# A change to a kernel

A Trainium2 kernel in raw Bass. Each change is traced through the code before it is run; then its result is given, and at the end why.

## The inputs

From the reference program:

~~~python
kernel_name = 'mk_flamingo_gated_d1_seqx_r4_56dd21'
~~~

The reference program's inputs, by name, type and shape:

~~~text
x: float32 [4, 512, 256]
ctx_768: float32 [4, 1601, 192]
g_xattn: float32 [1]
g_ffn: float32 [1]
L0_xattn_Wq: float32 [256, 256]
L0_xattn_bq: float32 [256]
L0_xattn_Wk: float32 [192, 256]
L0_xattn_bk: float32 [256]
L0_xattn_Wv: float32 [192, 256]
L0_xattn_bv: float32 [256]
L0_xattn_W1: float32 [256, 512]
L0_xattn_b1: float32 [512]
L0_xattn_W2: float32 [512, 256]
L0_xattn_b2: float32 [256]
L0_ffn_Wg_s: float32 [512, 256]
L0_ffn_Wu_s: float32 [512, 256]
L0_ffn_Wd_s: float32 [256, 512]
L0_ffn_Wg: float32 [8, 512, 256]
L0_ffn_Wu: float32 [8, 512, 256]
L0_ffn_Wd: float32 [8, 256, 512]
L0_ffn_Wr: float32 [8, 256]
L0_ffn_rb: float32 [8]
~~~

## The kernel

This version passes the check below. Parts that the changes do not touch are left out, as marked.

~~~python
from contextlib import ExitStack
import numpy as np
import concourse.bass as bass
from concourse import mybir
ALU = mybir.AluOpType
ACT = mybir.ActivationFunctionType
AX = mybir.AxisListType
F32 = mybir.dt.float32
F32R = mybir.dt.float32r
I32 = mybir.dt.int32
U32 = mybir.dt.uint32
P = 128
B, N, D = 4, 512, 256
M, C = 1601, 192
H, HD = 16, 16
F1 = 512
E = 8
DMA_RING = 4096
EPS = 1e-5
SCALE = HD ** -0.5
NT = N // P
# ... lines 22 to 28 stand in the diff
FK = F2 // P
TOP = 2
NBLK = (TOP * B * N - E) // P + E
NXB = 4
EARLY = 9
SLOTS = TOP * B * N
COMBINED = 4
# ... lines 36 to 38 left out
LAST = slice(TT - NT, TT)
# ... lines 40 to 44 left out
NR = 3
# ... lines 46 to 49 left out
ROWS = 64
VW = HD + 1
# ... lines 52 to 56 left out
    at = COMBINED * (i - (EARLY + NBLK + 3))
    return range(at, at + COMBINED) if 0 <= at < TT else range(0)
def ends():
    done = []
    for i in range(TT + NBLK + 2):
        t = tile_of(i - 2) if i >= 2 else None
        if t is not None and t in [c for j in range(i) for c in combines(j)]:
            done.append((t, "y_out", i - 1))
        done += [(t, "combined", t + 1) for t in combines(i) if t < EARLY or t + NBLK + 2 <= i]
    return done
def key_rows(mt):
    return min(P, M - mt * P)
def schedule():
# ... lines 70 to 78 left out
    def v_jobs(b):
        return [("V", b, g) for g in range(VJOBS)]
    chunks = [[] for _ in range(UNITS * MT)]
    ahead = []
    for u in range(1, UNITS):
        start = MT * (u - 1) - LEAD
        for n, chunk in enumerate(scores(u)):
# ... lines 86 to 91 left out
    for u in range(UNITS):
        b, hg = divmod(u, 4)
        at = {mt: others[MT * u + mt] for mt in range(MT)}
# ... lines 95 to 98 left out
        if hg == 0 and b > 0:
            for dt in range(2):
                at[4 + dt].append(("OT", b - 1, dt))
            for f, mt in enumerate((7, 8, 9, 11)):
                at[mt].append(("W1", b - 1, f))
            at[12].append(("W2", b - 1, 0))
        if hg == 1 and b > 0:
            at[0].append(("W2", b - 1, 1))
        if hg == 1 and b + 1 < B:
# ... lines 108 to 110 left out
        if hg == 2 and b + 1 < B:
            for mt, job in zip((0, 1, 3, 5, 6, 7, 8, 9, 11, 12), k_jobs(b + 1)[5:] + v_jobs(b + 1)):
                at[mt].append(job)
        if u == UNITS - 1:
            for n in range(B - 1):
# ... lines 116 to 121 left out
    parts = [k[6:7], k[7:8], q[1:2]] + [[("V", 0, g, i)] for g in range(VJOBS) for i in range(min(2, MT - 2 * g))]
    for n, pair in enumerate(scores(0)):
        early.append(pair)
        if n % 2 == 1 or n > 9:
            early += parts.pop(0) if parts else []
    for part in parts:
        early += part
    early += [("MX", 0)] + ahead
    b = B - 1
    last = ([("SUM", UNITS - 1), ("OT", b, 0), ("OT", b, 1)] + [("W1", b, f) for f in range(F1 // P)] +
            [("W2", b, 0), ("W2", b, 1)])
    return first, early, [(m // MT, m % MT, chunks[m], others[m]) for m in range(UNITS * MT)], last
def build(nc, I, O):
    with ExitStack() as whole:
        def kept(name, shape):
            return whole.enter_context(nc.sbuf_tensor(name, shape, F32))
        x1 = kept("x1", [P, TT, D])
        stats, mv = kept("stats", [P, TT, 6]), kept("mv", [P, TT, 2])
        veps, power, rstd = kept("veps", [P, TT]), kept("power", [P, TT]), kept("rstd", [P, TT])
        tg = kept("tg", [P, 2])
        ident = kept("ident", [P, P])
# ... lines 143 to 148 stand in the diff
        wgu_s = cold[:, 0:4 * F2].rearrange("p (k n) -> p k n", k=2)
        wd_s = cold[:, 4 * F2:4 * F2 + FK * D].rearrange("p (k n) -> p k n", k=FK)
# ... lines 151 to 157 stand in the diff
        rows = slice(k * P, (k + 1) * P)
        sp.dma_start(gu[:, k, 0:F2], I["WgT"][e, rows, :]).then_inc(done, 16)
        sp.dma_start(gu[:, k, F2:2 * F2], I["WuT"][e, rows, :]).then_inc(done, 16)
    sp.dma_start(down, I["WdT"][e].rearrange("(k p) n -> p k n", p=P)).then_inc(done, 16)
def rstd_on_pool(nc, pool, tiles, mv, veps, rstd, power, ready, at, done, before):
    n = tiles.stop - tiles.start
    pool.wait_ge(ready, at)
    nc.gpsimd.tensor_scalar(veps[:, tiles], mv[:, tiles, 1], EPS, None, ALU.add).then_inc(done, 1)
# ... lines 166 to 172 stand in the diff
                      if item[0] != "S" and (item[0] != "V" or item[3] == 0)]
    order = before + [job for _, _, _, jobs in steps for job in jobs] + last_jobs
    place = {job: n for n, job in enumerate(order)}
    pairs = [item for item in early if item[0] == "S"] + [pair for _, _, chunk, _ in steps for pair in chunk]
    pair_at = {pair: n for n, pair in enumerate(pairs)}
    ring = list(before)
    for u, mt, _, jobs in steps:
# ... lines 180 to 182 left out
    ring_at = {user: n for n, user in enumerate(ring)}
    def bank(user):
        return ring_at[user] % NR
# ... lines 186 to 188 left out
    by_act = [job for job in order if job[0] in ("XT", "V", "OT", "W1")]
    by_dve = [job for job in order if job[0] not in ("XT", "V", "OT", "W1")]
    leading = [job for job in order if job[0] in ("Q", "K")]
    freed = {job: n + 1 for jobs in (by_act, by_dve) for n, job in enumerate(jobs)}
    hi_count = {job: n + 1 for n, job in enumerate(leading)}
    def count(job):
        return place[job] + 1
    with ExitStack() as ctx:
        def sb(name, shape, dt=F32):
            return ctx.enter_context(nc.sbuf_tensor(name, shape, dt))
        def sem(name):
            return ctx.enter_context(nc.semaphore(name))
        s_ps = ctx.enter_context(nc.psum_tensor("s_ps", [P, NSP, 2, 512], F32))
        ring_ps = ctx.enter_context(nc.psum_tensor("ring_ps", [P, NR, 512], F32))
# ... lines 203 to 215 stand in the diff
        kc = parts[:, 4 * N:4 * (N + MP)].rearrange("p (t c n) -> p t c n", t=2, c=2).bitcast(F32R)
        vp = sb("vp", [P, 2, MT, H, VW])
        kst = [sb(f"kst{i}", [P, 2, MP], F32R) for i in range(NKB)]
        qst = [sb(f"qst{i}", [P, 2, N], F32R) for i in range(NKB)]
        warm = sb("warm", [P, TT])
        mpart = sb("mpart", [P, 2, 2, NT, 4])
        mx = sb("mx", [P, 4, NT])
# ... lines 223 to 225 left out
        rden = sb("rden", [P, NT, 4])
        onT = sb("onT", [P, NT, H, HD])
        onc = sb("onc", [P, 2, N])
        h1 = sb("h1", [P, F1 // P, N])
        gb2 = sb("gb2", [P, D])
        x_loaded, w_loaded = [sem(f"x_loaded{b}") for b in range(B)], sem("w_loaded")
        qk_loaded = sem("qk_loaded")
# ... lines 233 to 239 stand in the diff
        hi_ready = sem("hi_ready")
        xn_ready = sem("xn_ready")
        s_full, s_free = sem("s_full"), sem("s_free")
        job_full, free_act, free_dve = sem("job_full"), sem("free_act"), sem("free_dve")
        dve_part = sem("dve_part")
        stack_loaded = [sem(f"stack_loaded{i}") for i in range(NKB)]
        row_loaded = [sem(f"row_loaded{i}") for i in range(NKB)]
        mx_ready = sem("mx_ready")
        st_full, exp_done, pv_done, pv_free = sem("st_full"), sem("exp_done"), sem("pv_done"), sem("pv_free")
        xn2_ready = sem("xn2_ready")
        ws_loaded = sem("ws_loaded")
        stats_ready, stats2_ready = sem("stats_ready"), sem("stats2_ready")
# ... lines 252 to 258 stand in the diff
        block = ctx.enter_context(nc.Block())
        @block.sync
        def _(sp):
            def load_x(b):
# ... lines 263 to 274 stand in the diff
            for dst, r0, r1 in ((c0, 0, P), (c1, P, C)):
# ... lines 276 to 283 stand in the diff
                                 ).then_inc(half_loaded, 16)
                sp.wait_ge(free_dve, freed["Q", 0, 0])
                for c, part in ((0, 0), (1, 0), (2, 1)):
                    sp.dma_start(qst[0][c:P:4].bitcast(F32), qc[0:64, 0, part, :].bitcast(F32)
                                 ).then_inc(half_loaded, 16)
                sp.wait_ge(free_dve, freed["K", 0, 0, 3])
                for c, part in ((0, 0), (1, 1), (2, 0)):
                    sp.dma_start(kst[0][c:P:4, :, rest].bitcast(F32), kc[0:64, 0, part, rest].bitcast(F32)
                                 ).then_inc(stack_loaded[0], 16)
            def load_stacks(u):
                b, hg = divmod(u, 4)
                sp.wait_ge(free_dve, max(freed["K", b, hg // 2, 3], freed["Q", b, hg // 2]))
                if u >= NKB:
                    sp.wait_ge(st_full, 4 * MT * (u - NKB + 1))
                rows, dt = slice(64 * (hg % 2), 64 * (hg % 2) + 64), hg // 2
                for c, k_part, q_part in ((0, 0, 0), (1, 1, 0), (2, 0, 1)):
                    sp.dma_start(kst[u % NKB][c:P:4].bitcast(F32), kc[rows, dt, k_part, :].bitcast(F32)
                                 ).then_inc(stack_loaded[u % NKB], 16)
                    sp.dma_start(qst[u % NKB][c:P:4].bitcast(F32), qc[rows, dt, q_part, :].bitcast(F32)
                                 ).then_inc(stack_loaded[u % NKB], 16)
            def load_rows(u):
                sp.wait_ge(free_dve, freed["MX", u])
                sp.dma_start(qst[u % NKB][ROWS - 1:P:ROWS].rearrange("j p n -> j (p n)").bitcast(F32),
                             mneg[:].bitcast(F32)).then_inc(row_loaded[u % NKB], 16)
            sp.wait_ge(pool_ready, 3)
# ... lines 309 to 313 left out
            for b in range(2, B):
                load_x(b)
            for u in range(UNITS):
                b, hg = divmod(u, 4)
# ... lines 318 to 321 left out
                else:
                    sp.wait_ge(xn2_ready, NT * (B - 1))
                    sp.dma_start(rows_dram[0:LAST.start * P, :].rearrange("(t p) d -> p t d", p=P),
                                 xn2[:, 0:LAST.start, :]).then_inc(rows_stored, 16)
                if hg == 2 and b + 2 < B:
                    load_ctx(b + 2)
                if u == UNITS - 2:
                    sp.wait_ge(job_full, count(("V", B - 1, VJOBS - 1)))
                    load_expert(sp, I, E, wgu_s, wd_s, ws_loaded)
            sp.wait_ge(rows_stored, 16)
            sp.wait_ge(ws_loaded, 80)
        @block.gpsimd
        def _(pool):
            nc.gpsimd.memset(power[:], -0.5)
            nc.gpsimd.memset(ident[:], 0.0).then_inc(pool_ready, 1)
            pool.wait_ge(pool_ready, 1)
            nc.gpsimd.affine_select(out=ident[:], in_=ident[:], compare_op=ALU.not_equal, fill=1.0, base=0,
# ... lines 339 to 345 left out
            def make_rstd(b):
                rstd_on_pool(nc, pool, slice(b * NT, (b + 1) * NT), mv, veps, rstd, power, var_ready, first_at[b],
                             rstd_ready, 2 * b)
            def normalise(b):
                pool.wait_ge(rstd_ready, 2 * (b + 1))
                pool.wait_ge(job_full, count(("XT", b - 1, 1)))
                for t in range(NT):
                    i = b * NT + t
                    nc.gpsimd.tensor_scalar(xn[:, t, :], x1[:, i, :], mv[:, i, 0:1], rstd[:, i:i + 1],
                                            ALU.subtract, ALU.mult).then_inc(xn_ready, 1)
            def add_bias(b):
                pool.wait_ge(xn_ready, NT * (b + 1))
                pool.wait_ge(var_ready, first_at[b])
                for i in range(b * NT, (b + 1) * NT):
                    nc.gpsimd.tensor_tensor(x1[:, i, :], x1[:, i, :], gb2[:], ALU.add).then_inc(biased, 1)
            def second_norm(b):
                tiles = range(b * NT, (b + 1) * NT)
                rstd_on_pool(nc, pool, slice(b * NT, (b + 1) * NT), mv, veps, rstd, power, var_ready, second_at[b],
                             rstd_ready, 2 * (B + b))
                pool.wait_ge(rstd_ready, 2 * (B + b + 1))
                for t in tiles:
                    nc.gpsimd.tensor_scalar(xn2[:, t, :], x1[:, t, :], mv[:, t, 0:1], rstd[:, t:t + 1],
                                            ALU.subtract, ALU.mult).then_inc(xn2_ready, 1)
            make_rstd(0)
            pool.wait_ge(tanh_done, 1)
            pool.wait_ge(w_loaded, 16 * W_LOADS)
            nc.gpsimd.tensor_scalar(gb2[:], b2[:], tg[:, 0:1], None, ALU.mult).then_inc(gated, 1)
            pool.wait_ge(gated, 1)
            add_bias(0)
# ... lines 375 to 382 stand in the diff
                    add_bias(b + 2)
                if u == UNITS - 3:
                    for v in range(UNITS - NKB, UNITS):
                        pool.wait_ge(stack_loaded[v % NKB], stacks(v))
                    for done in range(B - 2):
                        second_norm(done)
                if u == UNITS - 2:
                    second_norm(B - 2)
# ... lines 391 to 404 stand in the diff
                             (b2[:], I["b2"].partition_broadcast(P)),
                             (gates[:, 0:1], I["g_xattn"].partition_broadcast(P)),
                             (gates[:, 1:2], I["g_ffn"].partition_broadcast(P)),
                             (wr[:], I["WrT"].rearrange("(k p) e -> p k e", p=P)),
                             (rb[:], I["rb"].partition_broadcast(P))):
                act.dma_start(dst, src).then_inc(w_loaded, 16)
            act.wait_ge(qk_loaded, 16 * QK_LOADS)
            nc.scalar.activation(warm[:], power[:], ACT.Identity)
            def take_pv(u):
                act.wait_ge(pv_done, MT * (u + 1))
                if u > 0:
                    act.wait_ge(job_full, count(("SUM", u - 1)))
                nc.scalar.activation(osb[:], pv_ps[:], ACT.Copy).then_inc(pv_free, 1)
            def take(job):
                kind, b = job[0], job[1]
                slot = ring_ps[:, bank(job)]
                if kind == "Q":
                    dt = job[2]
                    if dt == 0 and b > 0:
                        u = 4 * b - 1
                        act.wait_ge(stack_loaded[u % NKB], stacks(u))
                    act.wait_ge(job_full, count(job))
                    nc.scalar.activation(qc[:, dt, 0, :], slot, ACT.Identity, bias=bq[:, dt:dt + 1]
                                         ).then_inc(hi_ready, 1)
# ... lines 429 to 435 stand in the diff
                        act.wait_ge(job_full, count(("Q", b - 1, 1)))
                    act.wait_ge(job_full, count(job))
                    nc.scalar.activation(xnT[:, job[2], :], slot, ACT.Copy).then_inc(free_act, 1)
                elif kind == "V":
                    _, b, g = job
                    mts = min(2, MT - 2 * g)
                    w = key_rows(2 * g + mts - 1)
                    if b >= 2 and g == 0:
                        act.wait_ge(pv_done, 4 * MT * (b - 1))
                    act.wait_ge(job_full, count(job))
                    nc.scalar.activation(vp[0:w, b % 2, 2 * g:2 * g + mts, :, 0:HD],
                                         slot[0:w, 0:mts * D].rearrange("p (m h d) -> p m h d", h=H, d=HD), ACT.Copy
                                         ).then_inc(free_act, 1)
                elif kind == "OT":
# ... lines 450 to 456 stand in the diff
                        act.wait_ge(job_full, count(("W2", b - 1, 1)))
                    act.wait_ge(job_full, count(job))
                    nc.scalar.activation(h1[:, f, :], slot, ACT.Relu, bias=b1[:, f:f + 1]).then_inc(free_act, 1)
            for job in first:
                take(job)
            for job in before[len(first):]:
                take(job)
            act.wait_ge(w_loaded, 16 * W_LOADS)
            nc.scalar.activation(tg[:], gates[:], ACT.Tanh).then_inc(tanh_done, 1)
            def exp(idx):
# ... lines 467 to 471 left out
                nc.scalar.activation(probs[0:w, m % NPB, h, :], ring_ps[0:w, bank(("st", idx)), :], ACT.Exp,
# ... lines 473 to 489 left out
        def _(pe):
            def free_bank(user):
                if user is None:
                    return
                if user[0] == "st":
                    pe.wait_ge(exp_done, user[1] + 1)
                elif user in by_act:
# ... lines 497 to 514 stand in the diff
                slot = ring_ps[:, bank(job)]
                free_bank(bank_owner(job))
                kind = job[0]
                if kind == "XT":
                    _, b, dt = job
                    pe.wait_ge(xn_ready, NT * (b + 1))
                    for t in range(NT):
                        last = nc.tensor.transpose(slot[:, t * P:(t + 1) * P], xn[:, t, dt * P:(dt + 1) * P], ident[:])
                elif kind == "Q":
                    _, b, dt = job
                    pe.wait_ge(free_act, freed["XT", b, 1])
                    for k in range(2):
                        last = nc.tensor.matmul(slot, wq[:, k, dt * P:(dt + 1) * P], xnT[:, k, :],
                                                start=(k == 0), stop=(k == 1))
                elif kind == "K":
# ... lines 530 to 544 stand in the diff
                elif kind == "SUM":
                    pe.wait_ge(pv_free, job[1] + 2)
                    for t in range(NT):
                        last = nc.tensor.transpose(slot[:, t * P:(t + 1) * P], osb[:, t * P:(t + 1) * P], ident[:])
                elif kind == "OT":
                    _, b, dt = job
                    pe.wait_ge(free_dve, freed["SUM", 4 * b + 3])
                    heads = slice(dt * P // HD, (dt + 1) * P // HD)
                    for t in range(NT):
                        last = nc.tensor.transpose(slot[:, t * P:(t + 1) * P],
                                                   onT[:, t, heads, :].rearrange("p h d -> p (h d)"), ident[:])
                elif kind == "XT2":
                    _, b, k = job
                    pe.wait_ge(xn2_ready, NT * (b + 1))
                    for t in range(NT):
                        last = nc.tensor.transpose(slot[:, t * P:(t + 1) * P],
                                                   xn2[:, b * NT + t, k * P:(k + 1) * P], ident[:])
                elif kind == "LG":
                    b = job[1]
                    pe.wait_ge(free_dve, freed["XT2", b, 1])
                    for t in range(NT):
                        at = (b * NT + t) * P
                        for k in range(2):
                            last = nc.tensor.matmul(slot[:, t * E:(t + 1) * E], xn2T[:, k, at:at + P],
                                                    wr[:, k, :], start=(k == 0), stop=(k == 1))
                elif kind == "W1":
                    _, b, f = job
                    pe.wait_ge(free_act, freed["OT", b, 1])
                    for k in range(2):
                        last = nc.tensor.matmul(slot, w1[:, k, f * P:(f + 1) * P], onc[:, k, :],
                                                start=(k == 0), stop=(k == 1))
                elif kind == "W2":
                    _, b, half = job
                    pe.wait_ge(free_act, freed["W1", b, F1 // P - 1])
                    for i in range(2):
                        t = 2 * half + i
                        for k in range(F1 // P):
                            last = nc.tensor.matmul(slot[:, i * D:(i + 1) * D], h1[:, k, t * P:(t + 1) * P],
                                                    w2[:, k, :], start=(k == 0), stop=(k == F1 // P - 1))
                last.then_inc(job_full, 1)
            def score(pair):
# ... lines 586 to 593 left out
                for i in range(NT) if t == NT else (t,):
                    for j in range(2):
                        rows = slice(64 * j, 64 * j + ROWS - 1)
                        out = (s_ps[:, n % NSP, j, i * STAIL:(i + 1) * STAIL] if t == NT else
                               s_ps[:, n % NSP, j, 0:SFULL])
                        keys = slice(q * SFULL, MP if t == NT else (q + 1) * SFULL)
                        last = nc.tensor.matmul(out, qst[u % NKB][rows, p, i * P:(i + 1) * P],
                                                kst[u % NKB][rows, p, keys], start=True, stop=True)
                        if t < NT or i == NT - 1:
                            last.then_inc(s_full, 1)
            def st(idx):
# ... lines 605 to 610 left out
                rows = slice(64 * (h % 2), 64 * (h % 2) + ROWS)
                nc.tensor.matmul(ring_ps[0:w, bank(("st", idx)), :], kst[u % NKB][rows, h // 2, mt * P:mt * P + w],
                                 qst[u % NKB][rows, h // 2, :], start=True, stop=True).then_inc(st_full, 1)
            def pv(m):
                u, mt = divmod(m, MT)
                b, hg = divmod(u, 4)
                w = key_rows(mt)
                pe.wait_ge(exp_done, 4 * (m + 1))
                if mt == 0:
                    pe.wait_ge(free_act, freed["V", b, VJOBS - 1])
                    pe.wait_ge(pv_free, u + 1)
                values = vp[0:w, b % 2, mt].rearrange("p h o -> p (h o)")
                for h in range(4):
                    c0 = VW * (4 * hg + h)
                    c1 = min(c0 + 32, VW * H)
                    last = nc.tensor.matmul(pv_ps[32 * h:32 * h + c1 - c0, :], values[:, c0:c1],
# ... lines 627 to 633 stand in the diff
                    score(item)
                elif item[0] == "V":
                    half_value(item[2], item[3])
                else:
                    do(item)
            pe.wait_ge(free_dve, freed["MX", 0])
            pe.wait_ge(free_act, freed["V", 0, VJOBS - 1])
# ... lines 641 to 656 left out
            pv(MT * UNITS - 1)
            for job in last_jobs:
                do(job)
        @block.vector
        def _(dve):
            parts = [0]
            def own(ins):
# ... lines 664 to 672 stand in the diff
                for i in range(NT):
                    last = nc.vector.bn_stats(stats[:, i, :], x1[:, i, :])
                own(last)
                for i in range(NT):
                    last = nc.vector.bn_aggr(mv[:, i, :], stats[:, i, :])
                last.then_inc(var_ready, 1)
            def statistics(b, mt):
                if 1 <= mt <= NT:
                    dve.wait_ge(x_loaded[b], 16)
                    i = b * NT + mt - 1
                    nc.vector.bn_stats(stats[:, i, :], x1[:, i, :]).then_inc(stats_ready, 1)
                if mt == NT + 1:
                    dve.wait_ge(stats_ready, NT * b)
                    for t in range(b * NT, (b + 1) * NT):
                        last = nc.vector.bn_aggr(mv[:, t, :], stats[:, t, :])
                    last.then_inc(var_ready, 1)
            first_statistics()
            dve.wait_ge(qk_loaded, 16 * QK_LOADS)
            def normalise():
                dve.wait_ge(rstd_ready, 2)
                for t in range(NT):
                    nc.vector.tensor_scalar(xn[:, t, :], x1[:, t, :], mv[:, t, 0:1], rstd[:, t:t + 1],
                                            ALU.subtract, ALU.mult).then_inc(xn_ready, 1)
            def second_statistics(b, mt):
                i = b * NT + mt - 1
                if 1 <= mt <= NT:
                    dve.wait_ge(free_dve, freed["W2", b, 1])
                    nc.vector.bn_stats(stats[:, i, :], x1[:, i, :]).then_inc(stats2_ready, 1)
                if mt == NT + 1:
                    dve.wait_ge(stats2_ready, NT * (b + 1))
                    for t in range(b * NT, (b + 1) * NT):
                        last = nc.vector.bn_aggr(mv[:, t, :], stats[:, t, :])
                    last.then_inc(var_ready, 1)
            def top_of(pair):
# ... lines 707 to 716 left out
                if (p, t) == (1, NT):
                    dve.wait_ge(s_free, n + 1)
                    if u >= 1:
                        dve.wait_ge(job_full, count(("MX", u - 1)))
                    nc.vector.tensor_reduce(mx[:], mpart[:].rearrange("p j i t q -> p (j i) t q"), AX.X, ALU.max).then_inc(mx_ready, 1)
            def do(job):
                slot = ring_ps[:, bank(job)]
                kind = job[0]
                if kind in ("XT", "V", "OT", "W1"):
                    return
                dve.wait_ge(job_full, count(job))
                if kind == "LG":
                    at = job[1] * NT
                    nc.vector.tensor_tensor(logit[:, at:at + NT], slot[:, 0:NT * E].rearrange("p (t e) -> p t e", e=E),
                                            rb[:, None, :].to_broadcast([P, NT, E]), ALU.add
                                            ).then_inc(free_dve, 1)
                elif kind == "XT2":
                    _, b, k = job
                    nc.vector.tensor_copy(xn2T[:, k, b * N:(b + 1) * N], slot).then_inc(free_dve, 1)
                elif kind == "Q":
                    _, b, dt = job
                    dve.wait_ge(hi_ready, hi_count[job])
                    nc.vector.scalar_tensor_tensor(out=qc[:, dt, 1, :], in0=slot, scalar=bq[:, dt:dt + 1],
                                                   in1=qc[:, dt, 0, :].bitcast(F32), op0=ALU.add, op1=ALU.subtract
# ... lines 741 to 749 stand in the diff
                    u = job[1]
                    if u >= 1:
                        dve.wait_ge(row_loaded[(u - 1) % NKB], ROW_LOADS * ((u - 1) // NKB + 1))
                    nc.vector.tensor_scalar(mneg[:], slot[0:16, 0:P], -1.0, None, ALU.mult).then_inc(free_dve, 1)
                elif kind == "SUM":
                    u = job[1]
                    b, hg = divmod(u, 4)
                    if hg == 0 and b > 0:
                        dve.wait_ge(job_full, count(("OT", b - 1, 1)))
                    sums = slot.rearrange("p (t h j) -> p t h j", t=NT, h=4)
                    own(nc.vector.reciprocal(rden[:], sums[:, :, :, HD]))
                    nc.vector.tensor_tensor(onT[:, :, 4 * hg:4 * hg + 4, :], sums[:, :, :, 0:HD],
                                            rden[:, :, :, None].to_broadcast([P, NT, 4, HD]), ALU.mult
                                            ).then_inc(free_dve, 1)
                elif kind == "W2":
                    _, b, half = job
                    dve.wait_ge(biased, NT * (b + 1))
                    at = b * NT + 2 * half
                    nc.vector.scalar_tensor_tensor(out=x1[:, at:at + 2, :].rearrange("p t d -> p (t d)"), in0=slot,
                                                   scalar=tg[:, 0:1],
                                                   in1=x1[:, at:at + 2, :].rearrange("p t d -> p (t d)"),
                                                   op0=ALU.mult, op1=ALU.add).then_inc(free_dve, 1)
            normalise()
            for item in first + early:
                if item[0] == "S":
                    top_of(item)
                elif item[0] != "V":
                    do(item)
            for u, mt, chunk, jobs in steps:
                b, hg = divmod(u, 4)
# ... lines 780 to 785 left out
                if hg == 0 and b + 1 < B:
                    statistics(b + 1, mt)
                if hg == 3 and b > 0:
# ... lines 789 to 791 left out
def experts(nc, I, O, x1, stats, mv, veps, power, rstd, tg, ident, rows_dram, picked_dram, shared):
    xn2, xn2T, wgu_s, wd_s, wr, rb, logit = shared
    with ExitStack() as ctx:
        def sb(name, shape, dt=F32):
            return ctx.enter_context(nc.sbuf_tensor(name, shape, dt))
        def sem(name):
            return ctx.enter_context(nc.semaphore(name))
# ... lines 799 to 803 left out
        wd = sb("wd", [P, E, FK, D])
# ... lines 805 to 826 left out
        xb, xbT = sb("xb", [P, NXB, D]), sb("xbT", [P, 2, 2, P])
        ysb = sb("ysb", [P, NXB, D])
# ... lines 829 to 840 left out
        picked = wgu[:, 0:B].rearrange("p b k n -> p b (k n)").rearrange("p b (c t d) -> p b c t d", c=2, d=D)
# ... lines 842 to 858 left out
        picked_loaded = [sem(f"picked_loaded{b}") for b in range(B)]
# ... lines 860 to 863 left out
        def _(sp):
            for e in range(E):
                load_expert(sp, I, e, wgu[:, e], wd[:, e], w_e[e])
            for i in range(NXB):
                sp.wait_ge(y_stored[i], 16 * ((NBLK - 1 - i) // NXB + 1))
            for b in range(B):
                for c in range(2):
                    at = c * B * N + b * N
                    sp.dma_start(picked[:, b, c], picked_dram[at:at + N, :].rearrange("(t p) d -> p t d", p=P)
                                 ).then_inc(picked_loaded[b], 16)
            for t, last, count in ends():
                sp.wait_ge(y_out if last == "y_out" else combined, count)
                sp.dma_start(O["out"][t // NT, (t % NT) * P:(t % NT + 1) * P, :], x1[:, t, :]).then_inc(out_done, 16)
            sp.wait_ge(out_done, 16 * TT)
        @block.gpsimd
        def _(pool):
# ... lines 880 to 886 left out
            nc.gpsimd.iota(id_i[:], pattern=[[B * N, 2], [P, TT]], base=1, channel_multiplier=1).then_inc(consts, 1)
            nc.gpsimd.iota(trash_i[:], pattern=[[P, NBLK]], base=SLOTS + 1, channel_multiplier=1).then_inc(consts, 1)
            rstd_on_pool(nc, pool, LAST, mv, veps, rstd, power, ln, 1, sq, 0)
            def gather(r):
                if r >= NXB:
                    pool.wait_ge(t_full, r - NXB + 1)
                pool.indirect_dma_start(xb[:, r % NXB, :], None, rows_dram[:],
# ... lines 894 to 907 left out
        def _(act):
# ... lines 909 to 913 left out
            def take_ht(i):
# ... lines 915 to 917 left out
                nc.scalar.activation(hT[:, i % 2].rearrange("p k n -> p (k n)"), ht_ps[:, i % 2, :],
                                     ACT.Copy).then_inc(ht_copied, 1)
            for i in range(JOBS + 1):
                if i < JOBS:
                    silu(i)
                if i == 0:
                    act.wait_ge(xn2_ready, NT)
                    act.dma_start(rows_dram[LAST.start * P:LAST.stop * P, :].rearrange("(t p) d -> p t d", p=P),
# ... lines 926 to 932 left out
        def _(pe):
            owners = {}
            def turn_last():
                pe.wait_ge(xn2_ready, NT)
                for k, bank in enumerate((t_ps, y_ps)):
                    for t in range(NT):
                        last = nc.tensor.transpose(bank[:, t * P:(t + 1) * P],
                                                   xn2[:, LAST.start + t, k * P:(k + 1) * P], ident[:])
# ... lines 941 to 965 left out
            def turn_block(r):
# ... lines 967 to 969 left out
                for k in range(2):
                    last = nc.tensor.transpose(t_ps[:, k * P:(k + 1) * P], xb[:, r % NXB, k * P:(k + 1) * P], ident[:])
# ... lines 972 to 994 left out
            def turn_hidden(i):
# ... lines 996 to 998 left out
                for k in range(FK):
                    last = nc.tensor.transpose(ht_ps[:, i % 2, k * P:(k + 1) * P], h_sb[:, i % 2, k * P:(k + 1) * P],
                                               ident[:])
                last.then_inc(ht_full, 1)
            def down(i):
# ... lines 1004 to 1007 left out
                for k in range(FK):
                    w = wd_s[:, k, :] if tile_of(i) is not None else wd[:, bass.ds(owners[r], 1), k, :]
                    last = nc.tensor.matmul(y_ps[:, 0:D], hT[:, i % 2, k, :], w, start=(k == 0), stop=(k == FK - 1))
# ... lines 1011 to 1029 left out
        def _(dve):
# ... lines 1031 to 1036 left out
            for t in last_tiles:
                last = nc.vector.bn_stats(stats[:, t, :], x1[:, t, :])
            own(last)
            for t in last_tiles:
                last = nc.vector.bn_aggr(mv[:, t, :], stats[:, t, :])
            last.then_inc(ln, 1)
            dve.wait_ge(sq, 2)
            for t in last_tiles:
                nc.vector.tensor_scalar(xn2[:, t, :], x1[:, t, :], mv[:, t, 0:1], rstd[:, t:t + 1],
                                        ALU.subtract, ALU.mult).then_inc(xn2_ready, 1)
# ... lines 1047 to 1051 left out
            nc.vector.tensor_scalar(rows_f[:], count_f[:], float(P), None, ALU.mult)
            nc.vector.tensor_scalar(thr[:], count_f[:, 0:TT], float(P), None, ALU.mult)
            nc.vector.tensor_scalar(tri[:], tri_i[:], 0.0, None, ALU.is_gt)
            def take_last():
                dve.wait_ge(turned, 1)
                for k, bank in enumerate((t_ps, y_ps)):
                    nc.vector.tensor_copy(xn2T[:, k, LAST.start * P:LAST.stop * P], bank[:]).then_inc(xn2T_ready, 1)
# ... lines 1059 to 1078 left out
            def make_slots():
# ... lines 1080 to 1092 left out
                own(nc.vector.tensor_tensor(below[:], tri[:], nblk[:, None, :].to_broadcast([P, E, E]), ALU.mult))
                own(nc.vector.tensor_reduce(base[:], below[:], AX.X, ALU.add))
                own(nc.vector.tensor_scalar(base[:], base[:], float(P), None, ALU.mult))
# ... lines 1096 to 1098 left out
                for c in range(2):
                    own(nc.vector.tensor_tensor(pick[:], hot[:, c], pos[:], ALU.mult))
# ... lines 1101 to 1104 left out
                own(nc.vector.tensor_tensor(first_row[:], slot_f[:], lane[:], ALU.subtract))
            def make_hot(g):
# ... lines 1107 to 1109 left out
                tiles = slice(t, t + HOT)
# ... lines 1111 to 1114 left out
                nc.vector.tensor_tensor(hot_blk[:, c, tiles], in_blk[:],
                                        ids[:, c, tiles, None].to_broadcast([P, HOT, NCOL]), ALU.mult
                                        ).then_inc(hot_ready, 1)
            def make_lists():
                dve.wait_ge(held_full, 1)
                own(nc.vector.tensor_copy(held[:], t_ps[:, 3 * TT * E:3 * TT * E + NBLK]))
                own(nc.vector.tensor_scalar(second[:], held[:], float(B * N), float(-B * N), ALU.is_gt, ALU.mult))
# ... lines 1122 to 1128 left out
                own(nc.vector.scalar_tensor_tensor(out=pad[:], in0=held[:], scalar=0.0, in1=trash[:],
                                                   op0=ALU.is_equal, op1=ALU.mult))
# ... lines 1131 to 1133 left out
                own(nc.vector.tensor_scalar(gated[:], top[:, :, 0:2], tg[:, 1:2], None, ALU.mult))
            def hidden(i):
# ... lines 1136 to 1138 left out
                nc.vector.tensor_tensor(h_sb[:, i % 2, :], s_sb[:, i % 2, :], gu_ps[:, i % 2, 1, :],
                                        ALU.mult).then_inc(h_ready, 1)
# ... lines 1141 to 1145 left out
            def take_y(i):
                dve.wait_ge(y_full, i + 1)
                r, t = i - EARLY, tile_of(i)
                if t is not None:
                    if t >= EARLY and i + 2 > EARLY + NBLK + 3 + t // COMBINED:
                        dve.wait_ge(combined, t + 1)
                    nc.vector.scalar_tensor_tensor(out=x1[:, t, :], in0=y_ps[:, 0:D], scalar=tg[:, 1:2],
                                                   in1=x1[:, t, :], op0=ALU.mult, op1=ALU.add).then_inc(y_out, 1)
# ... lines 1154 to 1156 left out
                nc.vector.tensor_copy(ysb[:, r % NXB, :], y_ps[:, 0:D]).then_inc(y_out, 1)
            def combine(i):
                for c in range(2):
                    for t in combines(i):
# ... lines 1161 to 1165 left out
                        nc.vector.scalar_tensor_tensor(out=x1[:, t, :], in0=picked[:, t // NT, c, t % NT, :],
                                                       scalar=gated[:, t, c:c + 1], in1=x1[:, t, :], op0=ALU.mult,
# ... lines 1168 to 1189 left out
def turn(a, how):
    if how == "stacks":
        return by_stacks(a)
    if how == "stack columns":
        return by_stacks(a).reshape(-1, P).T
    if how == "columns":
        return a.reshape(-1, P).T
    return np.transpose(a, how) if how else a
_INS = {
# ... lines 1199 to 1205 stand in the diff
    "WgT": (("L0_ffn_Wg", "L0_ffn_Wg_s"), (0, 2, 1)), "WuT": (("L0_ffn_Wu", "L0_ffn_Wu_s"), (0, 2, 1)),
    "WdT": (("L0_ffn_Wd", "L0_ffn_Wd_s"), (0, 2, 1)),
    "WrT": ("L0_ffn_Wr", (1, 0)), "rb": ("L0_ffn_rb", None),
}
def kernel(**inputs):
    import concourse.bacc as bacc
    from concourse.bass_utils import run_bass_kernel_spmd
# ... lines 1213 to 1223 left out
    out = nc.dram_tensor("out_0", (B, N, D), F32, kind="ExternalOutput").ap()
# ... lines 1225 to 1227 left out
~~~

## The check

Each version is built for the chip and then run in the instruction-level simulator with its race detector on. The run must end, and the outputs must be finite and agree with the reference within bounds. A version can fail by a data race, a semaphore race, a deadlock, NaN or inf, wrong values, a read of memory that it has not written, or a refusal by the build. The simulator fills memory that was never written with NaN and refuses most reads of bytes that still belong to an earlier tile. The race detector takes semaphore waits and drains, with what follows from them, as order. Queue order serves between TensorE's matmuls and transposes, except in the row-tile case below; on another engine it does not order a compute instruction's write after an earlier compute instruction's read, whatever the distance. It also counts as data races, when nothing orders them, two engines on one PSUM bank and 32-partition quadrant, reads included; two matmuls from different row tiles of one tiling mode into one bank and quadrant; and two Pool instructions in which different Q7 cores both read or both write the same 16 partitions, the cores being counted from each operand's start partition. A wait on an engine's compute instruction covers its earlier compute instructions. Most reads of SBUF or PSUM bytes last written under another tensor's name are refused, padding included.

## Change 1, to the kernel above

~~~diff
--- before.py
+++ after.py
@@ -22,7 +22,7 @@
 TT = B * NT
 MT = (M + P - 1) // P
 MP = 1604
-KCH = MP // 4
+KCUT = (0, 402, 804, 1204, MP)
 VJOBS = (MT + 1) // 2
 UNITS = B * H // 4
 F2 = 512
@@ -143,6 +143,8 @@
         rows_dram = nc.dram_tensor("rows", (B * N, D), F32).ap()
         picked_dram = nc.dram_tensor("picked", (SLOTS + NBLK * P, D), F32).ap()
         parts = kept("parts", [P, 4 * (N + MP)])
+        with nc.sbuf_tensor("c0_lo", [P, MP], F32R) as c0_lo:
+            pass
         cold = kept("cold", [P, 2 * MP])
         xn2 = parts[:, 0:TT * D].rearrange("p (t d) -> p t d", d=D)
         xn2T = parts[:, TT * D:2 * TT * D].rearrange("p (k n) -> p k n", k=2)
@@ -151,7 +153,7 @@
         wr, rb = kept("wr", [P, 2, E]), kept("rb", [P, E])
         logit = kept("logit", [P, TT, E])
         shared = (xn2, xn2T, wgu_s, wd_s, wr, rb, logit)
-        attention(nc, I, x1, stats, mv, veps, power, rstd, tg, ident, rows_dram, parts, cold, shared)
+        attention(nc, I, x1, stats, mv, veps, power, rstd, tg, ident, rows_dram, parts, cold, c0_lo, shared)
         experts(nc, I, O, x1, stats, mv, veps, power, rstd, tg, ident, rows_dram, picked_dram, shared)
 def load_expert(sp, I, e, gu, down, done):
     for k in range(2):
@@ -166,7 +168,7 @@
     pool.wait_ge(done, before + 1)
     nc.gpsimd.tensor_tensor(rstd[:, tiles], veps[:, tiles], power[:, 0:n], ALU.pow).then_inc(done, 1)
 def attention(nc, I, x1, stats, mv, veps, power, rstd, tg, ident, rows_dram,
-              parts, cold, shared):
+              parts, cold, c0_lo, shared):
     xn2, xn2T, wgu_s, wd_s, wr, rb, logit = shared
     first, early, steps, last_jobs = schedule()
     before = first + [item[0:3] if item[0] == "V" else item for item in early
@@ -203,13 +205,19 @@
         pv_ps = ctx.enter_context(nc.psum_tensor("pv_ps", [P, 512], F32))
         gates = sb("gates", [P, 2])
         wq = sb("wq", [P, 2, D])
-        wk0, wk1 = sb("wk0", [P, D]), sb("wk1", [P, D])
-        wv0, wv1 = sb("wv0", [P, D]), sb("wv1", [P, D])
+        with nc.sbuf_tensor("w_rest", [P, 4 * D], F32R) as w_rest:
+            wk0_lo, wv0_lo, wk1_lo, wv1_lo = (w_rest[:, i * D:(i + 1) * D] for i in range(4))
+        w_kv = sb("w_kv", [P, 4 * D])
+        wk0, wv0, wk1, wv1 = (w_kv[:, i * D:(i + 1) * D] for i in range(4))
         bq, bk, b1 = sb("bq", [P, 2]), sb("bk", [P, 2]), sb("b1", [P, F1 // P])
         b2 = sb("b2", [P, D])
         w1 = sb("w1", [P, 2, F1])
         w2 = sb("w2", [P, F1 // P, D])
         c0, c1 = cold[:, 0:MP], cold[:, MP:2 * MP]
+        c0_hi, c1_both = sb("c0_hi", [P, MP], F32R), sb("c1_both", [P, MP], F32R)
+        wk0_hi, wv0_hi = sb("wk0_hi", [P, D], F32R), sb("wv0_hi", [P, D], F32R)
+        wk1_twice, wv1_twice = sb("wk1_twice", [P, D], F32R), sb("wv1_twice", [P, D], F32R)
+        bv = sb("bv", [P, 2])
         xn = sb("xn", [P, NT, D])
         xnT = sb("xnT", [P, 2, N])
         qc = parts[:, 0:4 * N].rearrange("p (t c n) -> p t c n", t=2, c=2).bitcast(F32R)
@@ -233,7 +241,8 @@
         ctx_loaded = sem("ctx_loaded")
         ctx_begun = sem("ctx_begun")
         half_loaded = sem("half_loaded")
-        padded = sem("padded")
+        ctx_hi, ctx_lo = sem("ctx_hi"), sem("ctx_lo")
+        w_hi, w_lo = sem("w_hi"), sem("w_lo")
         pool_ready = sem("pool_ready")
         var_ready, rstd_ready = sem("var_ready"), sem("rstd_ready")
         tanh_done = sem("tanh_done")
@@ -252,7 +261,7 @@
         biased = sem("biased")
         gated = sem("gated")
         rows_stored = sem("rows_stored")
-        QK_LOADS, W_LOADS = 5, 11
+        QK_LOADS, W_LOADS = 6, 12
         STACK_LOADS, ROW_LOADS = 16 * 6, 16
         def stacks(u):
             return STACK_LOADS * (u // NKB + 1) - (STACK_LOADS // 2 if u % NKB == 0 else 0)
@@ -263,12 +272,11 @@
                 sp.dma_start(x1[:, b * NT:(b + 1) * NT, :],
                              I["x"][b].rearrange("(t p) d -> p t d", p=P)).then_inc(x_loaded[b], 16)
             def load_ctx(b):
-                if b > 0:
-                    sp.wait_ge(job_full, count(("V", b - 1, VJOBS - 1)))
-                for dst, r0, r1 in ((c0, 0, P), (c1, P, C)):
-                    sp.dma_start(dst[0:r1 - r0, 0:M], I["ctxT"][b, r0:r1, :]).then_inc(ctx_loaded, 16)
-                    sp.dma_start(dst[0:r1 - r0, M:MP], I["ctxT"][b, r0:r1, 2 * M - MP:M]).then_inc(ctx_loaded, 16)
-            cut = 2 * KCH
+                sp.wait_ge(job_full, count(("V", b - 1, VJOBS - 1)))
+                for dst, r0, r1 in ((c0, 0, P), (c1[0:C - P], P, C), (c1[C - P:P], P, C)):
+                    sp.dma_start(dst[:, 0:M], I["ctxT"][b, r0:r1, :]).then_inc(ctx_loaded, 16)
+                    sp.dma_start(dst[:, M:MP], I["ctxT"][b, r0:r1, 2 * M - MP:M]).then_inc(ctx_loaded, 16)
+            cut = KCUT[2]
             sp.dma_start(c0[:, 0:cut], I["ctxT"][0, 0:P, 0:cut]).then_inc(ctx_begun, 16)
             sp.dma_start(c1[0:C - P, 0:cut], I["ctxT"][0, P:C, 0:cut]).then_inc(ctx_begun, 16)
             load_x(0)
@@ -276,8 +284,8 @@
                 sp.dma_start(dst[0:r1 - r0, cut:M], I["ctxT"][0, r0:r1, cut:M]).then_inc(ctx_loaded, 16)
                 sp.dma_start(dst[0:r1 - r0, M:MP], I["ctxT"][0, r0:r1, 2 * M - MP:M]).then_inc(ctx_loaded, 16)
             def load_first_stacks():
-                half = slice(0, 2 * KCH)
-                rest = slice(2 * KCH, MP)
+                half = slice(0, KCUT[2])
+                rest = slice(KCUT[2], MP)
                 sp.wait_ge(free_dve, freed["K", 0, 0, 1])
                 for c, part in ((0, 0), (1, 1), (2, 0)):
                     sp.dma_start(kst[0][c:P:4, :, half].bitcast(F32), kc[0:64, 0, part, half].bitcast(F32)
@@ -375,8 +383,30 @@
             make_rstd(1)
             normalise(1)
             add_bias(1)
+            def round_to(hi, raw, done):
+                nc.gpsimd.tensor_scalar(hi, raw, 1.0, None, ALU.mult).then_inc(done, 1)
+            def rest_of(lo, raw, hi, done):
+                nc.gpsimd.tensor_tensor(lo, raw, hi.bitcast(F32), ALU.subtract).then_inc(done, 1)
+            pool.wait_ge(job_full, count(("V", 0, VJOBS - 1)))
+            for raw, hi in ((wk0, wk0_hi), (wv0, wv0_hi), (wk1, wk1_twice), (wv1, wv1_twice)):
+                round_to(hi[:], raw, w_hi)
+            pool.wait_ge(w_hi, 4)
+            for raw, hi, lo, rows in ((wk0, wk0_hi, wk0_lo, P), (wv0, wv0_hi, wv0_lo, P),
+                                      (wk1, wk1_twice, wk1_lo, C - P), (wv1, wv1_twice, wv1_lo, C - P)):
+                rest_of(lo[0:rows], raw[0:rows], hi[0:rows, :], w_lo)
+            def part_ctx(b, q):
+                cols = slice(KCUT[q], KCUT[q + 1])
+                pool.wait_ge(ctx_loaded, 64 + 96 * b)
+                round_to(c0_hi[:, cols], c0[:, cols], ctx_hi)
+                round_to(c1_both[:, cols], c1[:, cols], ctx_hi)
+                pool.wait_ge(ctx_hi, 8 * (b - 1) + 2 * (q + 1))
+                rest_of(c0_lo[:, cols], c0[:, cols], c0_hi[:, cols], ctx_lo)
+                rest_of(c1_both[C - P:P, cols], c1[C - P:P, cols], c1_both[C - P:P, cols], ctx_lo)
             for u in range(UNITS):
                 b, hg = divmod(u, 4)
+                if hg == 1 and b + 1 < B:
+                    for q in range(4):
+                        part_ctx(b + 1, q)
                 if hg == 3 and b + 2 < B:
                     make_rstd(b + 2)
                     normalise(b + 2)
@@ -391,14 +421,13 @@
         @block.scalar
         def _(act):
             for dst, src in ((wk0[:], I["Wk"][0:P, :]), (wk1[0:C - P, :], I["Wk"][P:C, :]),
-                             (bk[:], I["bk"]),
+                             (wk1[C - P:P, :], I["Wk"][P:C, :]), (bk[:], I["bk"]),
                              (wq[:], I["Wq"].rearrange("(k p) n -> p k n", p=P)),
                              (bq[:], I["bq"])):
                 act.dma_start(dst, src).then_inc(qk_loaded, 16)
             act.wait_ge(pool_ready, 1)
-            act.wait_ge(padded, 2)
             for dst, src in ((wv0[:], I["Wv"][0:P, :]), (wv1[0:C - P, :], I["Wv"][P:C, :]),
-                             (wv1[C - P:C - P + 1, :], I["bv"].partition_broadcast(1)),
+                             (wv1[C - P:P, :], I["Wv"][P:C, :]), (bv[:], I["bv"]),
                              (w1[:], I["W1"].rearrange("(k p) n -> p k n", p=P)),
                              (w2[:], I["W2"].rearrange("(k p) n -> p k n", p=P)),
                              (b1[:], I["b1"]),
@@ -429,7 +458,7 @@
                 elif kind == "K":
                     _, b, dt, q = job
                     act.wait_ge(job_full, count(job))
-                    nc.scalar.activation(kc[:, dt, 0, q * KCH:(q + 1) * KCH], slot[:, 0:KCH], ACT.Identity,
+                    nc.scalar.activation(kc[:, dt, 0, KCUT[q]:KCUT[q + 1]], slot[:, 0:KCUT[q + 1] - KCUT[q]], ACT.Identity,
                                          bias=bk[:, dt:dt + 1]).then_inc(hi_ready, 1)
                 elif kind == "XT":
                     if b > 0:
@@ -450,7 +479,8 @@
                     if b > 0:
                         act.wait_ge(job_full, count(("W1", b - 1, F1 // P - 1)))
                     act.wait_ge(job_full, count(job))
-                    nc.scalar.activation(onc[:, job[2], :], slot, ACT.Copy).then_inc(free_act, 1)
+                    nc.scalar.activation(onc[:, job[2], :], slot, ACT.Identity, bias=bv[:, job[2]:job[2] + 1]
+                                         ).then_inc(free_act, 1)
                 elif kind == "W1":
                     f = job[2]
                     if b > 0:
@@ -497,18 +527,21 @@
                     pe.wait_ge(free_act, freed[user])
                 else:
                     pe.wait_ge(free_dve, freed[user])
-            def value_tile(slot, mt):
+            def value_tile(slot, b, mt):
                 w, i = key_rows(mt), mt % 2
-                for k, (c, wv) in enumerate(((c0, wv0), (c1, wv1))):
+                products = (((c0, wv0), (c1[0:C - P], wv1[0:C - P])) if b == 0 else
+                            ((c0_hi, wv0_hi), (c0_hi, wv0_lo), (c0_lo, wv0_hi),
+                             (c1_both, wv1_twice), (c1_both[0:C - P], wv1_lo[0:C - P])))
+                for k, (c, wv) in enumerate(products):
                     last = nc.tensor.matmul(slot[0:w, i * D:(i + 1) * D], c[:, mt * P:mt * P + w], wv[:, :],
-                                            start=(k == 0), stop=(k == 1))
+                                            start=(k == 0), stop=(k == len(products) - 1))
                 return last
             def half_value(g, i):
                 if i == 0:
                     free_bank(bank_owner(("V", 0, g)))
                 if (g, i) == (0, 0):
                     pe.wait_ge(w_loaded, 16 * W_LOADS)
-                last = value_tile(ring_ps[:, bank(("V", 0, g))], 2 * g + i)
+                last = value_tile(ring_ps[:, bank(("V", 0, g))], 0, 2 * g + i)
                 if i == 1 or 2 * g + 1 == MT:
                     last.then_inc(job_full, 1)
             def do(job):
@@ -530,15 +563,22 @@
                     _, b, dt, q = job
                     if b == 0:
                         pe.wait_ge(ctx_begun, 32)
-                    if b > 0 or q >= 2:
-                        pe.wait_ge(ctx_loaded, 64 * (b + 1))
-                    for k, (w, c) in enumerate(((wk0, c0), (wk1, c1))):
-                        last = nc.tensor.matmul(slot[:, 0:KCH], w[:, dt * P:(dt + 1) * P],
-                                                c[:, q * KCH:(q + 1) * KCH], start=(k == 0), stop=(k == 1))
+                        if q >= 2:
+                            pe.wait_ge(ctx_loaded, 64)
+                        products = ((wk0, c0), (wk1[0:C - P], c1[0:C - P]))
+                    else:
+                        pe.wait_ge(w_lo, 4)
+                        pe.wait_ge(ctx_lo, 8 * (b - 1) + 2 * (q + 1))
+                        products = ((wk0_hi, c0_hi), (wk0_lo, c0_hi), (wk0_hi, c0_lo),
+                                    (wk1_twice, c1_both), (wk1_lo[0:C - P], c1_both[0:C - P]))
+                    for k, (w, c) in enumerate(products):
+                        last = nc.tensor.matmul(slot[:, 0:KCUT[q + 1] - KCUT[q]], w[:, dt * P:(dt + 1) * P],
+                                                c[:, KCUT[q]:KCUT[q + 1]], start=(k == 0),
+                                                stop=(k == len(products) - 1))
                 elif kind == "V":
                     _, b, g = job
                     for mt in range(2 * g, min(2 * g + 2, MT)):
-                        last = value_tile(slot, mt)
+                        last = value_tile(slot, b, mt)
                 elif kind == "MX":
                     pe.wait_ge(mx_ready, job[1] + 1)
                     last = nc.tensor.transpose(slot[0:16, 0:P], mx[:].rearrange("p h t -> p (h t)"), ident[:])
@@ -627,7 +667,6 @@
                                             probs[0:w, m % NPB, h, :], start=(mt == 0), stop=(mt == MT - 1))
                 last.then_inc(pv_done, 1)
             pe.wait_ge(pool_ready, 2)
-            pe.wait_ge(padded, 3)
             pe.wait_ge(qk_loaded, 16 * QK_LOADS)
             for item in first + early:
                 if item[0] == "S":
@@ -664,9 +703,6 @@
                 parts[0] += 1
                 ins.then_inc(dve_part, 1)
                 dve.wait_ge(dve_part, parts[0])
-            nc.vector.memset(wk1[64:P, :], 0.0).then_inc(padded, 1)
-            nc.vector.memset(wv1[64:P, :], 0.0).then_inc(padded, 1)
-            nc.vector.memset(c1[64:P, :], 1.0).then_inc(padded, 1)
             nc.vector.memset(pv_ps[:], 0.0).then_inc(pv_free, 1)
             def first_statistics():
                 dve.wait_ge(x_loaded[0], 16)
@@ -741,9 +777,10 @@
                                                    ).then_inc(free_dve, 1)
                 elif kind == "K":
                     _, b, dt, q = job
-                    cols = slice(q * KCH, (q + 1) * KCH)
+                    cols = slice(KCUT[q], KCUT[q + 1])
                     dve.wait_ge(hi_ready, hi_count[job])
-                    nc.vector.scalar_tensor_tensor(out=kc[:, dt, 1, cols], in0=slot[:, 0:KCH], scalar=bk[:, dt:dt + 1],
+                    nc.vector.scalar_tensor_tensor(out=kc[:, dt, 1, cols], in0=slot[:, 0:KCUT[q + 1] - KCUT[q]],
+                                                   scalar=bk[:, dt:dt + 1],
                                                    in1=kc[:, dt, 0, cols].bitcast(F32), op0=ALU.add, op1=ALU.subtract
                                                    ).then_inc(free_dve, 1)
                 elif kind == "MX":
@@ -1199,7 +1236,7 @@
     "x": ("x", None), "g_xattn": ("g_xattn", None), "g_ffn": ("g_ffn", None),
     "Wq": ("L0_xattn_Wq", "stacks"), "bq": ("L0_xattn_bq", "stack columns"),
     "Wk": ("L0_xattn_Wk", "stacks"), "bk": ("L0_xattn_bk", "stack columns"),
-    "Wv": ("L0_xattn_Wv", None), "bv": ("L0_xattn_bv", None),
+    "Wv": ("L0_xattn_Wv", None), "bv": ("L0_xattn_bv", "columns"),
     "W1": ("L0_xattn_W1", None), "b1": ("L0_xattn_b1", "columns"),
     "W2": ("L0_xattn_W2", None), "b2": ("L0_xattn_b2", None),
     "ctxT": ("ctx_768", (0, 2, 1)),
~~~

### Trace

1. Hunks in order.
- `KCH` becomes `KCUT = (0, 402, 804, 1204, 1604)`; chunk widths 402, 402, 400, 400.
- `c0_lo` [P, 1604] F32R is allocated in a `with ... pass`, directly before `kept("cold")`, and passed to `attention`.
- `w_rest` [P, 1024] F32R is allocated and closed the same way, directly before `w_kv` [P, 1024]. New tensors: `c0_hi`, `c1_both`, `wk0_hi`, `wv0_hi`, `wk1_twice`, `wv1_twice`, `bv`.
- `padded` goes; `ctx_hi`, `ctx_lo`, `w_hi`, `w_lo` come. `QK_LOADS, W_LOADS = 6, 12`.
- `load_ctx` issues six DMAs and fills `c1[64:128]` with a second copy of ctx rows 128 to 191; `cut` and `half` become 804.
- Pool gains `round_to`, `rest_of`, `part_ctx`.
- ScalarE loads `wk1`, `wv1` twice and `bv` as columns; K takes use `KCUT`; OT adds the bias `bv`.
- PE: two products for b = 0, five for b > 0, with waits on `w_lo` and `ctx_lo`.
- VectorE loses three memsets; its K slices use `KCUT`. Host layout of `bv` becomes "columns".

2. Aliases. `c0_lo` is freed at once and `cold` is allocated next, so `c0_lo` (6416 bytes) lies on `c0 = cold[:, 0:MP]` if the allocator reuses the freed address. Likewise `w_rest` lies on `w_kv`, in the same order (wk0, wv0, wk1, wv1). Is any byte read under a name that did not write it last? `rest_of` reads `c0[:, cols]` (written by DMA as `cold`) and writes the same bytes as `c0_lo`; PE then reads them as `c0_lo`. The four chunks cover 0 to 1604. `load_ctx(b+2)` rewrites all of `c0` (`0:M` and `M:MP`) as `cold` before the next `round_to` reads it. `load_expert` rewrites `cold` columns 0 to 3072 before `wgu_s`, `wd_s` are read, after `job_full >= count(("V", 3, 6))`. For weights, `wk1_lo` and `wv1_lo` are written on rows 0:64 and read only as `[0:C - P]`; the raw weights are not read after `rest_of`. Every read has a writer under its own name, aliased or not.

3. DMA counts. QK list: wk0, wk1 twice, bk, wq, bq = 6. W list: wv0, wv1 twice, bv, w1, w2, b1, b2, two gates, wr, rb = 12. `ctx_loaded`: batch 0 gives 4 × 16 = 64, each `load_ctx` 6 × 16 = 96. Pool waits for `64 + 96 * b`: 160, 256, 352, each the full total of a batch. Can a later batch's increments meet an earlier wait? `load_ctx(2)` waits for V(1, 6), which follows PE's wait on `ctx_lo`, which follows Pool's wait at 160. The call of `load_ctx(1)` is in lines left out; its first line waits for V(0, 6), after PE's wait at 64. These waits are unambiguous.

4. Weight split on Pool. `pool.wait_ge(job_full, count(("V", 0, VJOBS - 1)))` comes before the in-place overwrite. V(0, 6) is the last V part in `early`; the placement of all eight K(0) jobs is partly left out, but `k[6:7], k[7:8]` stand ahead of the V parts. The raw loads are covered through PE's waits on `qk_loaded` and `w_loaded`. `w_hi` reaches 4 and is awaited before `rest_of`. The four `rest_of` touch disjoint columns, all start at partition 0, and PE waits `w_lo >= 4`. No order is missing here.

5. `part_ctx(1, q)` by hand. The Pool sequence for q = 0 (cols 0:402):
- A: `round_to(c0_hi, c0)`, `ctx_hi` = 1
- B: `round_to(c1_both, c1)`, `ctx_hi` = 2
- `wait_ge(ctx_hi, 2)`
- C: `rest_of(c0_lo[:, cols], c0[:, cols], c0_hi[:, cols])`, `ctx_lo` = 1
- D: `rest_of(c1_both[64:128], c1[64:128], c1_both[64:128])`, `ctx_lo` = 2

For q = 1 (cols 402:804): `wait_ge(ctx_loaded, 160)`, already met, then A', B'. The wait values run 2, 4, 6, 8 for b = 1, 10 to 16 for b = 2, 18 to 24 for b = 3, matching two increments per call. PE's `ctx_lo` waits use the same values.

6. Pool cores in step 5. D is the only new Pool instruction whose operands start at partition 64. The check counts cores from each operand's start partition, so in D core 0 handles partitions 64 to 79, core 3 partitions 112 to 127. In A, B, C, A', B' the operands start at 0, so partitions 64 to 79 belong to core 4. Is D ordered against those neighbours? Against A and B: yes, by `wait_ge(ctx_hi, 2)`, which also covers the read of `c1_both` after B's write. Against C: no line stands between the two `rest_of` calls. C reads partitions 64 to 79 with core 4 and D reads partitions 64 to 79 with core 0; both also write those partitions. Against A' and B': the only wait between is on `ctx_loaded`, a DMA count that says nothing of D; Pool never waits on `ctx_lo`. B' reads `c1` and writes `c1_both`, the very tensors D reads and writes, on partitions 64 to 127 with cores 4 to 7 against D's cores 0 to 3. The Trainium skill, GPSIMD Engine Reference, states that consecutive Pool instructions are no barrier between Q7 cores: each core starts the next instruction when its own share is done. The columns are disjoint (0:402 against 402:804), but the rule of the check is worded by 16 partitions and cores, not by bytes: different cores both reading or both writing the same 16 partitions. C with D, and D with A' and B', meet that wording in the first call, `part_ctx(1, 0)` at u = 1. This is a data race by the stated rule.

7. Reuse across batches. `round_to` for batch 2 overwrites `c0_hi`, `c1_both` that PE read for K(1), V(1). Pool waits for `ctx_loaded >= 256`; those DMAs were issued after `job_full >= count(("V", 1, 6))`, and in `schedule` the V jobs follow the K jobs. The same wait covers the DMA overwrite of `c0_lo` and `c1`, since K(1, ·, 3) waited `ctx_lo >= 8`. V(b) has no wait of its own but follows those K jobs on PE. The chain holds.

8. Deadlock? K(b+1) starts at hg = 1 (lines left out) and needs `part_ctx(b+1)`, which needs `load_ctx(b+1)`, issued for b > 0 at hg = 2 of batch b − 1 and itself waiting for V(b, 6), an earlier PE job. Pool's order is part_ctx(1), normalise(2), part_ctx(2), normalise(3), part_ctx(3); each prerequisite lies earlier on PE. No cycle appears in the printed lines.

9. Removed block. The three memsets go with both `padded` waits. Batch 0 now reads only `wk1[0:64]`, `wv1[0:64]`, `c1[0:64]`, all loaded; `c1[64:128]` is first read by B after `load_ctx(1)` wrote it. Nothing unwritten is read.

10. Values and operands. With `wk1_twice` = (hi, hi) and `c1_both` = (hi, lo) by partition half, the fourth product gives hi·hi + hi·lo, the fifth lo·hi; only lo·lo is dropped. `bv` after normalisation equals `bv` inside V because probabilities sum to 1; "columns" gives [128, 2] in plain head order, as `onc` has. Widths 402 and 400 fit one bank. All operands of the five products are F32R, and Pool touches SBUF only. The K = 64 matmuls of the new products start at partition 0. SBUF grows by 2 × 6416 + 4 × 1024 + 8 bytes; the total cannot be formed because allocations are left out.

11. Weighing. Counts, names and values close. The printed fault is step 6: the partition-64 `rest_of` runs unordered beside Pool instructions that start at partition 0, on every schedule, first in `part_ctx(1, 0)`. A refusal for space or for F32R output on Pool would come earlier but rests on nothing printed. If the detector needs overlapping bytes, the version would pass. The forecast is a data race on Pool.

Verdict before the run: it fails with a data race (chance of passing: 30 in 100).

### Result

The version failed with a data race.

~~~text
RaceCondition: Serialization hazard (Pool instruction with Q7 core 4 reading SBUF partitions 64-79 then Pool instruction with Q7 core 0 reading SBUF partitions 64-79): the earlier instruction is Pool instruction #43 and engine Pool is only synchronized with Pool instructions through #42 when the current instruction issues; two Q7 cores both reading, or both writing, the same 16 SBUF partitions at the same time can corrupt data and hang the Pool engine (seen on trn2 hardware). Make the Pool engine wait for the earlier instruction's completion before it issues the current one.
Earlier instruction:
I-315 :  PL TensorTensor wait:S[ctx_hi]>=2 out=[dt.float32r@c0_lo_set:[[1604, 128], [1, 402]]] in=[dt.float32@cold_set:[[3208, 128], [1, 402]], dt.float32@c0_hi_set:[[1604, 128], [1, 402]]] op=AluOpType.subtract  update:S[ctx_lo]++1
Current instruction:
I-316 :  PL TensorTensor out=[dt.float32r@c1_both_set+102656:[[1604, 64], [1, 402]]] in=[dt.float32@cold_set+206916:[[3208, 64], [1, 402]], dt.float32@c1_both_set+102656:[[1604, 64], [1, 402]]] op=AluOpType.subtract  update:S[ctx_lo]++1
~~~

## Trying a fix

Step 6 found this fault: I-315, Pool #43, is its C and I-316 its D, reading partitions 64-79 on cores 4 and 0 with Pool synchronized only through #42. D needs a `ctx_lo` wait before it and another after it, against the next call's `round_to` pair.

~~~diff
--- before.py
+++ after.py
@@ -402,5 +402,7 @@
                 pool.wait_ge(ctx_hi, 8 * (b - 1) + 2 * (q + 1))
                 rest_of(c0_lo[:, cols], c0[:, cols], c0_hi[:, cols], ctx_lo)
+                pool.wait_ge(ctx_lo, 8 * (b - 1) + 2 * q + 1)
                 rest_of(c1_both[C - P:P, cols], c1[C - P:P, cols], c1_both[C - P:P, cols], ctx_lo)
+                pool.wait_ge(ctx_lo, 8 * (b - 1) + 2 * (q + 1))
             for u in range(UNITS):
                 b, hg = divmod(u, 4)
~~~

`ctx_lo` is raised only by these two instructions, so the waits run 1, 2, 3, 4 up to 24, each met by the Pool instruction just issued; no cycle arises. Every Pool instruction beside D is then finished or held back, the normalising ones after q = 3 included. PE's waits keep their values. The remaining risk is a fault in the new products or the reuse of `cold` that the early stop hid, or one in left-out lines. Chance of passing: 82 in 100.

The patched version passed the check.

The run confirms that the two `ctx_lo` waits cure the fault: no race, deadlock or wrong value was left, though the patched version was not run on a chip. The patch gives up the overlap of the partition-64 `rest_of` with the Pool instructions before and after it, and nothing of the change. The second wait was not tested alone. No other printed Pool compute instruction starts off partition 0, so no further place shows the slip.

## Why change 1 failed

The deciding rule is the check's: two Q7 cores both reading, or both writing, the same 16 partitions need an order, even with disjoint bytes. The Trainium skill, GPSIMD Engine Reference, states that consecutive Pool instructions are no barrier between cores. Before the change, the printed Pool compute instructions all started at partition 0, so each core kept its own partitions. On trn2 this overlap can corrupt data and hang the engine.

The trace in hindsight. Step 6 decided it and holds: it named the pair that the run then reported. Its second pair, the partition-64 `rest_of` against the next `round_to` calls, is closed in the patched version by the second added wait; a version with the first wait alone was not run.

Step 10's "SBUF grows by 2 × 6416 + 4 × 1024 + 8 bytes" counts `c0_hi` and `c1_both`, four weight tensors and `bv` per partition, 16936 in all; that sum is right if `c0_lo` and `w_rest` take no space of their own.

The results settle step 11's doubts: overlapping bytes are not needed for the race, and the build accepted the space and the F32R output on Pool. Steps 2, 3, 4 and 8 rested in part on allocator reuse or left-out lines; the pass of the patched version showed no fault there.

To carry over. When a change adds a Pool compute instruction whose operands start at another partition than those of the Pool instructions near it, count the cores from each start. Where different cores both read or both write the same 16 partitions, check that a completion wait or an explicit drain orders the two instructions, on both sides of the new one, even where the columns or tensors differ.
